# A change to a kernel

A Trainium2 kernel in raw Bass. Each change is traced through the code before it is run; then its result is given, and at the end why.

## The inputs

From the reference program:

~~~python
kernel_name = 'mk_metaformer_d1_conv_nhwc256_r2_f0bee3'
~~~

The reference program's inputs, by name, type and shape:

~~~text
x: float32 [4, 56, 56, 128]
L0_conv_w_reduce: float32 [128, 32]
L0_conv_gamma: float32 [32]
L0_conv_beta: float32 [32]
L0_conv_mean: float32 [32]
L0_conv_var: float32 [32]
L0_conv_w_span: float32 [32, 784]
L0_conv_b_span: float32 [784]
L0_ffn_gate_w: float32 [128, 8]
L0_ffn_gate_b: float32 [8]
L0_ffn_W1: float32 [8, 128, 256]
L0_ffn_b1: float32 [8, 256]
L0_ffn_W2: float32 [8, 256, 128]
L0_ffn_b2: float32 [8, 128]
~~~

## The kernel

This version passes the check below. Parts that the changes do not touch are left out, as marked.

~~~python
from contextlib import ExitStack
import concourse.bass as bass
from concourse import mybir
F32 = mybir.dt.float32
F32R = mybir.dt.float32r
U32 = mybir.dt.uint32
ALU = mybir.AluOpType
ACT = mybir.ActivationFunctionType
AX = mybir.AxisListType
def metaformer_kernel(nc, x, w_reduce, gamma, beta, mean, var, w_span, b_span,
                      gate_w, gate_b, W1, b1, W2, b2, out):
    B, H, W, C = x.shape
    CR = w_reduce.shape[1]
    E = gate_w.shape[1]
    HID = W1.shape[2]
    K = 7
    PAD = K // 2
    G = w_span.shape[1] // (K * K)
    CG = C // G
    assert B == 4 and C == 128 and CR == 32 and HID == 2 * 128
    T = 2 * W
    R = 4
    N = R * T
    QN = H // R
    STEPS = 2 * R
    assert STEPS == E
    WP = W + 2 * PAD
    HP = H + 2 * PAD
    JS = [(0, 4), (4, 3)]
    FOLDS = [2, 2]
    ROWC = K * C
    KR = 3 * CR + 2
    LN1_EPS, LN2_EPS, BN_EPS = 1e-6, 1e-5, 1e-3
    def group(q, bo, d):
        return q + (bo + d) // 2, (bo + d) % 2
    def exists(q):
        return not isinstance(q, int) or 0 <= q < QN
    def some(value):
        return not isinstance(value, int) or value > 0
    ctx = ExitStack()
    with ctx:
        def sb(name, shape, dt=F32):
            return ctx.enter_context(nc.sbuf_tensor(name, shape, dt))
        def bank(name):
            return ctx.enter_context(nc.psum_tensor(name, [128, 512], F32))
        def sem(name):
            return ctx.enter_context(nc.semaphore(name))
        ident = sb("ident", [128, 128])
        minus_half = sb("minus_half", [128, R])
        wred3 = sb("wred3", [128, 3 * CR])
        bn_in = sb("bn_in", [3 * CR, 4])
        bn_ve = sb("bn_ve", [3 * CR, 1])
        bn_rs = sb("bn_rs", [3 * CR, 1])
        bn_scale = sb("bn_scale", [3 * CR, 1])
        bn_ms = sb("bn_ms", [3 * CR, 1])
        bn_bias = sb("bn_bias", [3 * CR, 1])
        wk = sb("wk", [KR, K * K * G], F32R)
        wk_lo = sb("wk_lo", [KR, K * K * G], F32R)
        w1_hi = sb("w1_hi", [128, E * HID], F32R)
        w1_lo = sb("w1_lo", [128, E * HID], F32R)
        b1_t = sb("b1_t", [128, E * 2])
        w2_t = sb("w2_t", [128, E * 2 * C])
        b2_rows = sb("b2_rows", [R * E, R * C])
        gate_raw = sb("gate_raw", [128, E])
        gate_hi = sb("gate_hi", [128, E], F32R)
        gate_lo = sb("gate_lo", [128, E], F32R)
        gate_bias = sb("gate_bias", [128, R * E])
# ... lines 68 to 81 left out
        prod = [sb(f"prod{i}", [128, JS[i % 2][1] * ROWC]) for i in range(4)]
        convT = sb("convT", [128, N])
        x_res = [sb(f"x_res{i}", [128, R * C]) for i in range(2)]
        t_row = sb("t_row", [128, R * C])
# ... lines 86 to 107 left out
        cw = [sb(f"cw{i}", [128, R * E]) for i in range(2)]
        cwT = sb("cwT", [R * E, T])
        hT = [[sb(f"hT{i}{f}", [128, N]) for f in range(2)] for i in range(2)]
        acc = [sb(f"acc{i}", [128, R * C]) for i in range(2)]
        kg_bank = [bank("kg0"), bank("kg1")]
        conv_bank = bank("conv")
        misc = bank("misc")
        h_bank = [bank("h0"), bank("h1")]
        y_bank = [bank("y0"), bank("y1")]
        consts_in = sem("consts_in")
        wk_row_in = sem("wk_row_in")
        x_in_loaded = [sem(f"x_in_loaded{i}") for i in range(2)]
        stage_loaded = [sem(f"stage_loaded{i}") for i in range(2)]
        x_res_loaded = [sem(f"x_res_loaded{i}") for i in range(2)]
        out_stored = [sem(f"out_stored{i}") for i in range(2)]
        pool_const = sem("pool_const")
        bn_step = sem("bn_step")
        bn_pow = sem("bn_pow")
        bn_ready = sem("bn_ready")
        split_step = sem("split_step")
        wk_lo_ready = sem("wk_lo_ready")
        ln1_step = sem("ln1_step")
        mv1_ready = sem("mv1_ready")
        pow1_done = sem("pow1_done")
        rstd1_ready = sem("rstd1_ready")
# ... lines 133 to 145 left out
        t_done = sem("t_done")
# ... lines 147 to 159 left out
        cw_ready = sem("cw_ready")
        cwT_done = sem("cwT_done")
        cwT_ready = sem("cwT_ready")
        b2_done = sem("b2_done")
        acc_init = sem("acc_init")
        h_ready = sem("h_ready")
        gelu_done = sem("gelu_done")
        y_done = sem("y_done")
        acc_done = sem("acc_done")
        wk_raw = prod[1][0:KR, 0:K * K * G]
        w1_raw = prod[0][:, 0:E * HID]
        N_CONSTS = (3 + 12 + 5) + (2 + R + 2 + 2 + R)
        block = ctx.enter_context(nc.Block())
        def image_rows(dram, row, bo, bi):
            return dram[2 * bo + bi, bass.ds(row, R), :, :].rearrange("h w c -> w h c")
        def half_rows(tile, bi):
            return tile[bi:T:2, :].rearrange("w (h c) -> w h c", c=C)
        def shifted(tile, r, j):
            lo = 2 * (r * WP + 2 * PAD - j)
            return tile[:, lo:lo + T]
        def interior(tile):
            return tile.rearrange("p (r w) -> p r w", w=2 * WP)[:, :, 2 * PAD:2 * PAD + T]
        @block.sync
        def _(sp):
            def at(value):
                return value if isinstance(value, int) else sp.snap(value)
            def load_x(row, bo):
                for bi in range(2):
                    sp.dma_start(half_rows(x_in[bo], bi), image_rows(x, row, bo, bi)).then_inc(x_in_loaded[bo], 16)
            def load_stage(q, bo):
                n = 2 * q + bo
                lo = at((bo * HP + PAD) * C + R * C * q)
                if some(n - 1):
                    sp.wait_ge(xt_done, n - 1)
                sp.dma_start(stage[bo][0:T, :], xn[0:T, bass.ds(lo, R * C)]) \
                    .then_inc(stage_loaded[bo], 16)
            def slot(q, bo):
                ql, bl = group(q, bo, 3)
                qx, bx = group(q, bo, 1)
                if exists(qx):
                    row = at(R * ql)
                    sp.wait_ge(xn_ready, 2 * q + bo + 2)
                if exists(ql):
                    load_x(row, bl)
                if exists(qx):
                    load_stage(qx, bx)
                qp, bp = group(q, bo, -1)
                if exists(qp):
                    n = 2 * qp + bp
                    row = at(R * qp)
                    if some(n - 1):
                        sp.wait_ge(t_done, n - 1)
                    for bi in range(2):
                        sp.dma_start(half_rows(x_res[bp], bi), image_rows(x, row, bp, bi)) \
                            .then_inc(x_res_loaded[bp], 16)
                qo, bo_ = group(q, bo, -3)
                if exists(qo):
                    store(qo, bo_)
            def store(q, bo):
                row = at(R * q)
                sp.wait_ge(acc_done, E * (2 * q + bo + 1))
                for bi in (1, 0):
                    sp.dma_start(image_rows(out, row, bo, bi), half_rows(acc[bo], bi)).then_inc(out_stored[bo], 16)
            load_x(0, 0)
            load_x(0, 1)
            for c in range(3):
                sp.dma_start(wred3[:, c * CR:(c + 1) * CR], w_reduce).then_inc(consts_in, 16)
                for v, a in enumerate((gamma, beta, mean, var)):
                    sp.dma_start(bn_in[c * CR:(c + 1) * CR, v:v + 1], a.rearrange("(p a) -> p a", a=1)) \
                        .then_inc(consts_in, 16)
            for c in range(3):
                sp.dma_start(wk_raw[c * CR:(c + 1) * CR, :], w_span).then_inc(consts_in, 16)
            for c in range(2):
                sp.dma_start(wk_raw[3 * CR + c:3 * CR + c + 1, :], b_span.rearrange("(a n) -> a n", a=1)) \
                    .then_inc(consts_in, 16)
            sp.wait_ge(xn_ready, 1)
            load_x(R, 0)
            load_stage(0, 0)
            sp.wait_ge(wk_lo_ready, 1)
            sp.dma_start(wk[KR - 1:KR, :].bitcast(F32), wk_lo[KR - 1:KR, :].bitcast(F32)).then_inc(wk_row_in, 16)
            for q in range(2):
                slot(q, 0)
                slot(q, 1)
            with sp.Fori(2, QN - 2) as q:
                slot(q, 0)
                slot(q, 1)
            for q in range(QN - 2, QN + 1):
                slot(q, 0)
                slot(q, 1)
            store(QN - 1, 1)
            for bo in range(2):
                sp.wait_ge(out_stored[bo], 32 * QN)
        @block.gpsimd
        def _(pool):
            pool.memset(ident[:, :], 0.0).then_inc(pool_const, 1)
            pool.memset(minus_half[:, :], -0.5).then_inc(pool_const, 1)
            for i in range(2):
                pool.memset(rT[i][:, :].bitcast(F32), 0.0).then_inc(pool_const, 1)
            pool.memset(b2_rows[:, :], 0.0).then_inc(pool_const, 1)
            for bo in range(2):
                for top_row in (0, PAD + H):
                    lo = (bo * HP + top_row) * C
                    pool.memset(xn[0:T, lo:lo + PAD * C], 0.0).then_inc(pool_const, 1)
            pool.wait_ge(pool_const, 9)
            pool.affine_select(out=ident[:, :], in_=ident[:, :], compare_op=ALU.not_equal, fill=1.0, base=0,
                               pattern=[[-1, 128]], channel_multiplier=1).then_inc(pool_const, 1)
            pool.wait_ge(pool_const, 10)
            for i in range(2):
                pool.memset(rT[i][3 * CR:KR, :].bitcast(F32), 1.0).then_inc(pool_const, 1)
            pool.wait_ge(pool_const, 12)
            for e in range(E):
                pool.memset(expert_no[:, e:R * E:E], float(e)).then_inc(pool_const, 1)
            pool.wait_ge(bn_step, 1)
            nc.gpsimd.tensor_tensor(bn_rs[:, :], bn_ve[:, :], minus_half[0:3 * CR, 0:1], ALU.pow).then_inc(bn_pow, 1)
            def rstd(n, ve, nm, rs, nb, mv_ready, pow_done, ready, used):
                pool.wait_ge(mv_ready, 2 * n + 2)
                if some(n):
                    pool.wait_ge(used, n)
                nc.gpsimd.tensor_tensor(rs[0:T, :], ve[0:T, :], minus_half[0:T, :], ALU.pow).then_inc(pow_done, 1)
                pool.wait_ge(pow_done, n + 1)
                nc.gpsimd.tensor_tensor(nb[0:T, :], nm[0:T, :], rs[0:T, :], ALU.mult).then_inc(ready, 1)
            def rstd1(q, bo):
                rstd(2 * q + bo, ve1, nm1, rs1, nb1, mv1_ready, pow1_done, rstd1_ready, xn_ready)
            def feat_lo(q, bo):
                n = 2 * q + bo
                pool.wait_ge(feat_read, 2 * n + 2)
                inside = interior(rT[bo][2 * CR:3 * CR, :])
                nc.gpsimd.tensor_tensor(inside, r_lin[2 * CR:3 * CR, :].rearrange("p (r w) -> p r w", w=T),
                                        inside.bitcast(F32), ALU.subtract).then_inc(feat_ready, 1)
                pool.wait_ge(feat_ready, n + 1)
            def folds(q, bo, u):
# ... lines 291 to 300 left out
            def slot(q, bo):
                for u in range(STEPS):
                    if exists(q):
                        folds(q, bo, u)
                    qp, bp = group(q, bo, -1)
                    if u == 2 and exists(qp):
                        rstd(2 * qp + bp, ve2, nm2, rs2, nb2, mv2_ready, pow2_done, rstd2_ready, tn_ready)
                    ql, bl = group(q, bo, 3)
                    if u == 3 and exists(ql):
                        rstd1(ql, bl)
                    qx, bx = group(q, bo, 1)
                    if u == 4 and exists(qx):
                        pool.wait_ge(folds_done, STEPS * (2 * q + bo) + u + 1)
                        feat_lo(qx, bx)
            for d in range(3):
                rstd1(*group(0, 0, d))
                if d == 0:
                    pool.wait_ge(rstd1_ready, 1)
                    feat_lo(0, 0)
            for q in range(2):
# ... lines 321 to 327 left out
                slot(q, 1)
        @block.scalar
        def _(act):
            act.dma_start(w1_raw.rearrange("p (e h) -> p e h", e=E), W1.rearrange("e d h -> d e h")) \
                .then_inc(consts_in, 16)
            act.dma_start(gate_raw[:, :], gate_w).then_inc(consts_in, 16)
            for r in range(R):
                act.dma_start(gate_bias[0:T, r * E:(r + 1) * E], gate_b.partition_broadcast(T)) \
                    .then_inc(consts_in, 16)
            with nc.allow_non_contiguous_dma(reason="2048 bias values, once"):
                for f in range(2):
                    act.dma_start(b1_t[:, f:2 * E:2], b1[:, f * 128:(f + 1) * 128].rearrange("e p -> p e")) \
                        .then_inc(consts_in, 16)
            for f in range(2):
                act.dma_start(w2_t[:, :].rearrange("p (e f c) -> p e f c", e=E, f=2)[:, :, f, :],
                              W2[:, f * 128:(f + 1) * 128, :].rearrange("e p c -> p e c")).then_inc(consts_in, 16)
            act.wait_ge(pool_const, 9)
            for r in range(R):
                act.dma_start(b2_rows[r * E:(r + 1) * E, r * C:(r + 1) * C], b2).then_inc(consts_in, 16)
            def apply1(q, bo):
                n = 2 * q + bo
                act.wait_ge(rstd1_ready, n + 1)
                for r in range(R):
                    ins = act.activation(xn[0:T, bass.ds((bo * HP + PAD + r) * C + R * C * q, C)],
                                         x_in[bo][0:T, r * C:(r + 1) * C], ACT.Identity,
                                         bias=nb1[0:T, r:r + 1], scale=rs1[0:T, r:r + 1])
                ins.then_inc(xn_ready, 1)
            def take_xnT(q, bo):
                n = 2 * q + bo
                act.wait_ge(xt_done, n + 1)
                if some(n):
                    act.wait_ge(feat_done, n)
                act.activation(xnT[:, :], misc[:, 0:N], ACT.Copy).then_inc(xnT_ready, 1)
            def features(q, bo):
                n = 2 * q + bo
                act.wait_ge(feat_done, n + 1)
                if some(n - 1):
                    act.wait_ge(kg_ready, STEPS * (n - 1))
                if some(n):
                    act.wait_ge(feat_ready, n)
                act.activation(interior(rT[bo][0:3 * CR, :]),
                               misc[0:3 * CR, 0:N].rearrange("p (r w) -> p r w", w=T),
                               ACT.Relu, bias=bn_bias[:, :], scale=bn_scale[:, :]).then_inc(feat_read, 1)
                act.activation(r_lin[2 * CR:3 * CR, :], misc[2 * CR:3 * CR, 0:N], ACT.Relu,
                               bias=bn_bias[2 * CR:3 * CR, :], scale=bn_scale[2 * CR:3 * CR, :]) \
                    .then_inc(feat_read, 1)
# ... lines 374 to 380 left out
            def apply2(q, bo):
                n = 2 * q + bo
                act.wait_ge(rstd2_ready, n + 1)
                if some(n):
                    act.wait_ge(tnT_done, n)
                for r in range(R):
                    ins = act.activation(tn[0:T, r * C:(r + 1) * C], t_row[0:T, r * C:(r + 1) * C], ACT.Identity,
                                         bias=nb2[0:T, r:r + 1], scale=rs2[0:T, r:r + 1])
                ins.then_inc(tn_ready, 1)
            def take_tn_hi(q, bo):
                n = 2 * q + bo
                act.wait_ge(tnT_done, n + 1)
                if some(n - 1):
                    act.wait_ge(h_ready, 2 * E * (n - 1))
                act.activation(tn_hi[bo][:, :], misc[:, 0:N], ACT.Copy).then_inc(tn_hi_ready, 1)
            def exps(q, bo):
                n = 2 * q + bo
                act.wait_ge(shift_ready, n + 1)
                if some(n):
                    act.wait_ge(cw_ready, n)
                act.activation(ex[0:T, :], lshift[0:T, :], ACT.Exp).then_inc(ex_ready, 1)
            def gelus(q, bo, e):
                m = E * (2 * q + bo) + e
                for f in range(2):
                    act.wait_ge(h_ready, 2 * m + f + 1)
                    if some(m - 1):
                        act.wait_ge(y_done, m - 1)
                    act.activation(hT[e % 2][f][:, :], h_bank[f][:, 0:N], ACT.Gelu,
                                   bias=b1_t[:, 2 * e + f:2 * e + f + 1]).then_inc(gelu_done, 1)
            def slot(q, bo):
                for u in range(STEPS):
                    qe, be = group(q, bo, -2)
                    if exists(qe):
                        gelus(qe, be, u)
                    ql, bl = group(q, bo, 3)
                    qx, bx = group(q, bo, 1)
                    qp, bp = group(q, bo, -1)
                    if u == 1 and exists(qx):
                        take_xnT(qx, bx)
                    if u == 1 and exists(qp):
                        take_conv(qp, bp)
                    if u == 3 and exists(qx):
                        features(qx, bx)
                    if u == 3 and exists(qp):
                        apply2(qp, bp)
                    if u == 4 and exists(qp):
                        take_tn_hi(qp, bp)
                    if u == 4 and exists(ql):
                        apply1(ql, bl)
                    if u == 6 and exists(qp):
                        exps(qp, bp)
            for d in range(3):
                apply1(*group(0, 0, d))
                if d == 0:
                    take_xnT(0, 0)
                    act.wait_ge(bn_ready, 2)
                    act.wait_ge(pool_const, 20)
                    features(0, 0)
            act.wait_ge(consts_in, 16 * N_CONSTS)
            for q in range(2):
                slot(q, 0)
                slot(q, 1)
            with act.Fori(2, QN - 2) as q:
                slot(q, 0)
                slot(q, 1)
# ... lines 446 to 449 left out
        def _(dve):
            def moments(n, src, st, both, diff, var_in, sq, ve, nm, eps, step, ready, used):
                for r in range(R):
                    ins = dve.bn_stats(st[0:T, r, :], src[0:T, r * C:(r + 1) * C])
                ins.then_inc(step, 1)
                dve.wait_ge(step, 3 * n + 1)
                nc.vector.tensor_tensor(both[0:T], st[0:T, :, 0:3], st[0:T, :, 3:6], ALU.add)
                nc.vector.tensor_tensor(diff[0:T, :], st[0:T, :, 1], st[0:T, :, 4], ALU.subtract).then_inc(step, 1)
                dve.wait_ge(step, 3 * n + 2)
                if some(n):
# ... lines 460 to 466 left out
            def moments1(q, bo):
                dve.wait_ge(x_in_loaded[bo], 32 * q + 32)
                moments(2 * q + bo, x_in[bo], st1, *mv1, ve1, nm1, LN1_EPS, ln1_step, mv1_ready, rstd1_ready)
            def products(q, bo, u):
                m = STEPS * (2 * q + bo) + u
                r, half = u // 2, u % 2
                jn = JS[half][1]
                if u == 0:
                    qn, _ = group(q, bo, 2)
                    dve.wait_ge(xn_ready, 2 * q + bo + 3 if exists(qn) else 2 * QN)
                dve.wait_ge(kg_ready, m + 1)
                if some(m - 3):
                    dve.wait_ge(conv_done, m - 3)
                xs = xn[0:T, bass.ds((bo * HP + r) * C + R * C * q, ROWC)]
                xs = xs.rearrange("p (a b) -> p a b", b=CG).unsqueeze(1).to_broadcast([T, jn, K * G, CG])
                ks = kg_bank[half][0:T, 0:jn * K * G].rearrange("p (j a) -> p j a", j=jn)
                ks = ks.unsqueeze(3).to_broadcast([T, jn, K * G, CG])
                po = prod[u % 4][0:T, :].rearrange("p (j a b) -> p j a b", j=jn, b=CG)
                nc.vector.tensor_tensor(po, ks, xs, ALU.mult).then_inc(prod_done, 1)
            def add_expert(q, bo, e):
                m = E * (2 * q + bo) + e
                dve.wait_ge(y_done, m + 1)
                if e == 0:
                    dve.wait_ge(acc_init, 2 * q + bo + 1)
                else:
                    dve.wait_ge(acc_done, m)
                for r in range(R):
                    rows = acc[bo][0:T, r * C:(r + 1) * C]
                    ins = dve.scalar_tensor_tensor(out=rows, in0=y_bank[e % 2][0:T, r * C:(r + 1) * C],
                                                   scalar=cw[bo][0:T, r * E + e:r * E + e + 1], in1=rows,
                                                   op0=ALU.mult, op1=ALU.add)
                ins.then_inc(acc_done, 1)
            def start_acc(q, bo):
                n = 2 * q + bo
                dve.wait_ge(b2_done, n + 1)
                dve.wait_ge(t_done, n + 1)
                if some(q):
                    dve.wait_ge(out_stored[bo], 32 * q)
                nc.vector.tensor_tensor(acc[bo][0:T, :], misc[0:T, 0:R * C], t_row[0:T, :], ALU.add) \
                    .then_inc(acc_init, 1)
            def residual(q, bo):
                n = 2 * q + bo
                dve.wait_ge(back_done, n + 1)
                dve.wait_ge(x_res_loaded[bo], 32 * q + 32)
                if some(n):
                    dve.wait_ge(acc_init, n)
                    dve.wait_ge(tn_ready, n)
                nc.vector.tensor_tensor(t_row[0:T, :], misc[0:T, 0:R * C], x_res[bo][0:T, :], ALU.add) \
                    .then_inc(t_done, 1)
                dve.wait_ge(t_done, n + 1)
                moments(n, t_row, st2, *mv2, ve2, nm2, LN2_EPS, ln2_step, mv2_ready, rstd2_ready)
            def take_tn_lo(q, bo):
                dve.wait_ge(tn_hi_ready, 2 * q + bo + 1)
                nc.vector.tensor_tensor(tn_lo[bo][:, :], misc[:, 0:N], tn_hi[bo][:, :].bitcast(F32), ALU.subtract) \
                    .then_inc(tn_lo_ready, 1)
            def per_row(tile):
                return tile[0:T, :].rearrange("p (r e) -> p r e", e=E)
            def spread(tile):
                return tile.to_broadcast([T, R, E])
            SOFT = 9
# ... lines 527 to 538 left out
            def top2_weights(q, bo):
# ... lines 540 to 554 left out
                dve.wait_ge(soft_step, SOFT * n + 7)
                nc.vector.tensor_tensor(eqs[0:T, :], eq0[0:T, :], eq1[0:T, :], ALU.add).then_inc(soft_step, 1)
                nc.vector.tensor_tensor(per_row(exk), per_row(ex), spread(erec[0:T, :].unsqueeze(2)),
                                        ALU.mult).then_inc(soft_step, 1)
                dve.wait_ge(soft_step, SOFT * n + 9)
                nc.vector.tensor_tensor(cw[bo][0:T, :], exk[0:T, :], eqs[0:T, :], ALU.mult).then_inc(cw_ready, 1)
            def take_cwT(q, bo):
                n = 2 * q + bo
                dve.wait_ge(cwT_done, n + 1)
                if some(n):
                    dve.wait_ge(b2_done, n)
                dve.tensor_copy(cwT[:, :], misc[0:R * E, 0:T]).then_inc(cwT_ready, 1)
            def slot(q, bo):
                for u in range(STEPS):
                    if exists(q):
                        products(q, bo, u)
                    qe, be = group(q, bo, -3 if u == 0 else -2)
                    if exists(qe):
                        add_expert(qe, be, (u - 1) % E)
                    qg, bg = group(q, bo, -2)
                    if u == 0 and exists(qg):
                        start_acc(qg, bg)
                    qp, bp = group(q, bo, -1)
                    ql, bl = group(q, bo, 3)
                    if u == 3 and exists(ql):
                        moments1(ql, bl)
                    if not exists(qp):
                        continue
                    if u == 2:
                        residual(qp, bp)
                    if u == 4:
                        take_tn_lo(qp, bp)
                    if u == 5:
                        shift_logits(qp, bp)
                    if u == 6:
                        top2_weights(qp, bp)
                    if u == 7:
                        take_cwT(qp, bp)
            moments1(0, 0)
            dve.wait_ge(consts_in, 16 * N_CONSTS)
            dve.tensor_scalar(bn_ve[:, :], bn_in[:, 3:4], BN_EPS, None, ALU.add).then_inc(bn_step, 1)
            wk_order = wk_raw.rearrange("p (g i j) -> p j i g", g=G, i=K)
            for j in range(K):
                dve.tensor_copy(wk[:, j * K * G:(j + 1) * K * G].rearrange("p (i g) -> p i g", g=G),
                                wk_order[:, j, :, :]).then_inc(split_step, 1)
            dve.wait_ge(split_step, K)
            for j in range(K):
                part = slice(j * K * G, (j + 1) * K * G)
                ins = nc.vector.tensor_tensor(wk_lo[:, part].rearrange("p (i g) -> p i g", g=G), wk_order[:, j, :, :],
                                              wk[:, part].bitcast(F32).rearrange("p (i g) -> p i g", g=G),
                                              ALU.subtract)
            ins.then_inc(wk_lo_ready, 1)
            dve.wait_ge(wk_lo_ready, 1)
            dve.tensor_copy(wk[CR:2 * CR, :], wk_lo[CR:2 * CR, :].bitcast(F32)).then_inc(split_step, 1)
            dve.wait_ge(bn_pow, 1)
            nc.vector.tensor_tensor(bn_scale[:, :], bn_rs[:, :], bn_in[:, 0:1], ALU.mult).then_inc(bn_ready, 1)
            dve.wait_ge(bn_ready, 1)
            nc.vector.tensor_tensor(bn_ms[:, :], bn_scale[:, :], bn_in[:, 2:3], ALU.mult).then_inc(bn_step, 1)
            dve.wait_ge(bn_step, 2)
            nc.vector.tensor_tensor(bn_bias[:, :], bn_in[:, 1:2], bn_ms[:, :], ALU.subtract).then_inc(bn_ready, 1)
            moments1(0, 1)
            dve.tensor_copy(w1_hi[:, :], w1_raw).then_inc(split_step, 1)
            dve.tensor_copy(gate_hi[:, :], gate_raw[:, :]).then_inc(split_step, 1)
            dve.wait_ge(split_step, K + 3)
            nc.vector.tensor_tensor(w1_lo[:, :], w1_raw, w1_hi[:, :].bitcast(F32), ALU.subtract).then_inc(split_step, 1)
            nc.vector.tensor_tensor(gate_lo[:, :], gate_raw[:, :], gate_hi[:, :].bitcast(F32), ALU.subtract) \
                .then_inc(split_step, 1)
            moments1(1, 0)
            dve.wait_ge(split_step, K + 5)
            dve.wait_ge(pool_const, 20)
            for q in range(2):
                slot(q, 0)
                slot(q, 1)
            with dve.Fori(2, QN - 2) as q:
                slot(q, 0)
                slot(q, 1)
            for q in range(QN - 2, QN + 1):
                slot(q, 0)
                slot(q, 1)
            add_expert(QN - 1, 1, E - 1)
        @block.tensor
        def _(pe):
            ident_row = ident[0:T, 0:T]
            def transpose_in(q, bo):
                n = 2 * q + bo
                pe.wait_ge(stage_loaded[bo], 16 * q + 16)
                if some(n):
                    pe.wait_ge(feat_read, 2 * n)
                if some(n - 2):
                    pe.wait_ge(acc_init, n - 2)
                for r in range(R):
                    mm = pe.transpose(misc[:, r * T:(r + 1) * T], stage[bo][0:T, r * C:(r + 1) * C], ident_row)
                mm.then_inc(xt_done, 1)
            def reduce_channels(q, bo):
                n = 2 * q + bo
                pe.wait_ge(xnT_ready, n + 1)
                if some(n - 1):
                    pe.wait_ge(t_done, n - 1)
                pe.matmul(misc[0:3 * CR, 0:N], wred3[:, :], xnT[:, :], start=True, stop=True) \
                    .then_inc(feat_done, 1)
            def kernels(q, bo, u):
                m = STEPS * (2 * q + bo) + u
                r, half = u // 2, u % 2
                if u == 0:
                    pe.wait_ge(feat_ready, 2 * q + bo + 1)
                if some(m - 1):
                    pe.wait_ge(prod_done, m - 1)
                j0, jn = JS[half]
                for j in range(j0, j0 + jn):
                    mm = pe.matmul(kg_bank[half][0:T, (j - j0) * K * G:(j - j0 + 1) * K * G],
                                   shifted(rT[bo], r, j), wk[:, j * K * G:(j + 1) * K * G],
                                   start=True, stop=True)
                mm.then_inc(kg_ready, 1)
# ... lines 668 to 684 left out
            def transpose_back(q, bo):
# ... lines 686 to 688 left out
                if exists(qx):
                    pe.wait_ge(xnT_ready, n + 3)
                else:
                    pe.wait_ge(acc_init, n)
                for r in range(R):
                    mm = pe.transpose(misc[0:T, r * C:(r + 1) * C], convT[:, r * T:(r + 1) * T], ident[:, :])
                mm.then_inc(back_done, 1)
# ... lines 696 to 718 left out
            def expert_bias(q, bo):
                pe.wait_ge(cwT_ready, 2 * q + bo + 1)
                for r in range(R):
                    mm = pe.matmul(misc[0:T, r * C:(r + 1) * C], cwT[:, :], b2_rows[:, r * C:(r + 1) * C],
                                   start=True, stop=True)
                mm.then_inc(b2_done, 1)
            def expert_in(q, bo, e):
                m = E * (2 * q + bo) + e
                if e == 0:
                    pe.wait_ge(tn_lo_ready, 2 * q + bo + 1)
                for f in range(2):
                    if some(m):
                        pe.wait_ge(gelu_done, 2 * m - 1 + f)
                    at = slice(e * HID + f * 128, e * HID + (f + 1) * 128)
                    to = h_bank[f][:, 0:N]
                    pe.matmul(to, w1_hi[:, at], tn_hi[bo][:, :], start=True, stop=False)
                    pe.matmul(to, w1_hi[:, at], tn_lo[bo][:, :], start=False, stop=False)
                    pe.matmul(to, w1_lo[:, at], tn_hi[bo][:, :], start=False, stop=True).then_inc(h_ready, 1)
            def expert_out(q, bo, e):
                m = E * (2 * q + bo) + e
                pe.wait_ge(gelu_done, 2 * m + 2)
                if some(m - 1):
                    pe.wait_ge(acc_done, m - 1)
                for r in range(R):
                    for f in range(2):
                        mm = pe.matmul(y_bank[e % 2][0:T, r * C:(r + 1) * C], hT[e % 2][f][:, r * T:(r + 1) * T],
                                       w2_t[:, (2 * e + f) * C:(2 * e + f + 1) * C], start=(f == 0), stop=(f == 1))
                mm.then_inc(y_done, 1)
            def slot(q, bo):
                qx, bx = group(q, bo, 1)
                qp, bp = group(q, bo, -1)
                qe, be = group(q, bo, -2)
                for u in range(STEPS):
                    qk, bk = (q, bo) if u < STEPS - 1 else (qx, bx)
                    if exists(qk):
                        kernels(qk, bk, (u + 1) % STEPS)
                    if exists(qe):
                        expert_in(qe, be, u)
                    if u == 0 and exists(qe):
                        expert_bias(qe, be)
                    if u == 1 and exists(qx):
                        transpose_in(qx, bx)
                    if u == 2 and exists(qp):
                        transpose_back(qp, bp)
                    if u == 3 and exists(qx):
                        reduce_channels(qx, bx)
                    if u == 4 and exists(qp):
                        transpose_tn(qp, bp)
                    if u == 5 and exists(qp):
                        gate(qp, bp)
                    if u == 7 and exists(qp):
                        transpose_cw(qp, bp)
                    qc, bc = (qp, bp) if u < 2 else (q, bo)
                    if exists(qc):
                        gather_taps(qc, bc, (u - 2) % STEPS)
                    if exists(qe):
                        expert_out(qe, be, u)
            pe.wait_ge(pool_const, 20)
            pe.wait_ge(consts_in, 16 * N_CONSTS)
            transpose_in(0, 0)
            reduce_channels(0, 0)
            pe.wait_ge(split_step, K + 5)
            pe.wait_ge(wk_row_in, 16)
            kernels(0, 0, 0)
            for q in range(2):
                slot(q, 0)
                slot(q, 1)
            with pe.Fori(2, QN - 2) as q:
                slot(q, 0)
                slot(q, 1)
# ... lines 789 to 791 left out
_INS = ['x', 'L0_conv_w_reduce', 'L0_conv_gamma', 'L0_conv_beta', 'L0_conv_mean', 'L0_conv_var', 'L0_conv_w_span',
        'L0_conv_b_span', 'L0_ffn_gate_w', 'L0_ffn_gate_b', 'L0_ffn_W1', 'L0_ffn_b1', 'L0_ffn_W2', 'L0_ffn_b2']
_OUTS = [((4, 56, 56, 128), 'float32')]
def kernel(**inputs):
# ... lines 796 to 801 left out
    for name in _INS:
        a = _np.ascontiguousarray(inputs[name])
        arrays[f"in_{name}_dram"] = a
        args.append(nc.dram_tensor(f"in_{name}_dram", a.shape, _mybir.dt.from_np(a.dtype), kind="ExternalInput").ap())
    for i, (shape, dtype) in enumerate(_OUTS):
        dt = _mybir.dt.from_np(_np.dtype(dtype))
        args.append(nc.dram_tensor(f"out_{i}_dram", shape, dt, kind="ExternalOutput").ap())
# ... lines 809 to 813 left out
~~~

## The check

Each version is built for the chip and then run in the instruction-level simulator with its race detector on. The run must end, and the outputs must be finite and agree with the reference within bounds. A version can fail by a data race, a semaphore race, a deadlock, NaN or inf, wrong values, a read of memory that it has not written, or a refusal by the build. The simulator fills memory that was never written with NaN and refuses most reads of bytes that still belong to an earlier tile.

## Change 1, to the kernel above

~~~diff
--- before.py
+++ after.py
@@ -31,8 +31,12 @@
     ROWC = K * C
     KR = 3 * CR + 2
     LN1_EPS, LN2_EPS, BN_EPS = 1e-6, 1e-5, 1e-3
+    LAG_IN, LAG_OUT, LAG_ADD = 13, 14, 15
     def group(q, bo, d):
         return q + (bo + d) // 2, (bo + d) % 2
+    def expert_at(q, bo, u, lag):
+        d, e = divmod(u - lag, STEPS)
+        return (*group(q, bo, d), e)
     def exists(q):
         return not isinstance(q, int) or 0 <= q < QN
     def some(value):
@@ -56,6 +60,7 @@
         bn_bias = sb("bn_bias", [3 * CR, 1])
         wk = sb("wk", [KR, K * K * G], F32R)
         wk_lo = sb("wk_lo", [KR, K * K * G], F32R)
+        w1_raw = sb("w1_raw", [128, E * HID])
         w1_hi = sb("w1_hi", [128, E * HID], F32R)
         w1_lo = sb("w1_lo", [128, E * HID], F32R)
         b1_t = sb("b1_t", [128, E * 2])
@@ -114,7 +119,8 @@
         misc = bank("misc")
         h_bank = [bank("h0"), bank("h1")]
         y_bank = [bank("y0"), bank("y1")]
-        consts_in = sem("consts_in")
+        feature_in = sem("feature_in")
+        expert_in_sb = sem("expert_in_sb")
         wk_row_in = sem("wk_row_in")
         x_in_loaded = [sem(f"x_in_loaded{i}") for i in range(2)]
         stage_loaded = [sem(f"stage_loaded{i}") for i in range(2)]
@@ -126,6 +132,8 @@
         bn_ready = sem("bn_ready")
         split_step = sem("split_step")
         wk_lo_ready = sem("wk_lo_ready")
+        w1_hi_ready = sem("w1_hi_ready")
+        experts_split = sem("experts_split")
         ln1_step = sem("ln1_step")
         mv1_ready = sem("mv1_ready")
         pow1_done = sem("pow1_done")
@@ -161,14 +169,15 @@
         cwT_done = sem("cwT_done")
         cwT_ready = sem("cwT_ready")
         b2_done = sem("b2_done")
-        acc_init = sem("acc_init")
+        b2_added = sem("b2_added")
         h_ready = sem("h_ready")
         gelu_done = sem("gelu_done")
         y_done = sem("y_done")
+        y_weighed = sem("y_weighed")
         acc_done = sem("acc_done")
         wk_raw = prod[1][0:KR, 0:K * K * G]
-        w1_raw = prod[0][:, 0:E * HID]
-        N_CONSTS = (3 + 12 + 5) + (2 + R + 2 + 2 + R)
+        N_FEATURE = 3 + 4
+        N_EXPERT = 3 + 2 + 2 + R
         block = ctx.enter_context(nc.Block())
         def image_rows(dram, row, bo, bi):
             return dram[2 * bo + bi, bass.ds(row, R), :, :].rearrange("h w c -> w h c")
@@ -212,31 +221,45 @@
                     for bi in range(2):
                         sp.dma_start(half_rows(x_res[bp], bi), image_rows(x, row, bp, bi)) \
                             .then_inc(x_res_loaded[bp], 16)
-                qo, bo_ = group(q, bo, -3)
+                qo, bo_ = group(q, bo, -2)
                 if exists(qo):
                     store(qo, bo_)
+            def load_weights():
+                sp.dma_start(w1_raw[:, :].rearrange("p (e h) -> p e h", e=E), W1.rearrange("e d h -> d e h")) \
+                    .then_inc(expert_in_sb, 16)
+                sp.dma_start(gate_raw[:, :], gate_w).then_inc(expert_in_sb, 16)
+                sp.dma_start(gate_bias[0:T, :].rearrange("p (r e) -> p r e", e=E),
+                             gate_b.partition_broadcast(T).unsqueeze(1).to_broadcast([T, R, E])) \
+                    .then_inc(expert_in_sb, 16)
+                with nc.allow_non_contiguous_dma(reason="2048 bias values, once"):
+                    for f in range(2):
+                        sp.dma_start(b1_t[:, f:2 * E:2], b1[:, f * 128:(f + 1) * 128].rearrange("e p -> p e")) \
+                            .then_inc(expert_in_sb, 16)
+                for f in range(2):
+                    sp.dma_start(w2_t[:, :].rearrange("p (e f c) -> p e f c", e=E, f=2)[:, :, f, :],
+                                 W2[:, f * 128:(f + 1) * 128, :].rearrange("e p c -> p e c")) \
+                        .then_inc(expert_in_sb, 16)
+                sp.wait_ge(pool_const, 9)
+                for r in range(R):
+                    sp.dma_start(b2_rows[r * E:(r + 1) * E, r * C:(r + 1) * C], b2).then_inc(expert_in_sb, 16)
             def store(q, bo):
                 row = at(R * q)
                 sp.wait_ge(acc_done, E * (2 * q + bo + 1))
                 for bi in (1, 0):
                     sp.dma_start(image_rows(out, row, bo, bi), half_rows(acc[bo], bi)).then_inc(out_stored[bo], 16)
             load_x(0, 0)
+            sp.dma_start(wk_raw[0:3 * CR, :].rearrange("(a p) n -> a p n", a=3),
+                         w_span.unsqueeze(0).to_broadcast([3, CR, K * K * G])).then_inc(feature_in, 16)
+            sp.dma_start(wk_raw[3 * CR:KR, :], b_span.partition_broadcast(2)).then_inc(feature_in, 16)
+            sp.dma_start(wred3[:, :].rearrange("p (a d) -> p a d", a=3),
+                         w_reduce.unsqueeze(1).to_broadcast([128, 3, CR])).then_inc(feature_in, 16)
             load_x(0, 1)
-            for c in range(3):
-                sp.dma_start(wred3[:, c * CR:(c + 1) * CR], w_reduce).then_inc(consts_in, 16)
-                for v, a in enumerate((gamma, beta, mean, var)):
-                    sp.dma_start(bn_in[c * CR:(c + 1) * CR, v:v + 1], a.rearrange("(p a) -> p a", a=1)) \
-                        .then_inc(consts_in, 16)
-            for c in range(3):
-                sp.dma_start(wk_raw[c * CR:(c + 1) * CR, :], w_span).then_inc(consts_in, 16)
-            for c in range(2):
-                sp.dma_start(wk_raw[3 * CR + c:3 * CR + c + 1, :], b_span.rearrange("(a n) -> a n", a=1)) \
-                    .then_inc(consts_in, 16)
             sp.wait_ge(xn_ready, 1)
             load_x(R, 0)
             load_stage(0, 0)
             sp.wait_ge(wk_lo_ready, 1)
             sp.dma_start(wk[KR - 1:KR, :].bitcast(F32), wk_lo[KR - 1:KR, :].bitcast(F32)).then_inc(wk_row_in, 16)
+            load_weights()
             for q in range(2):
                 slot(q, 0)
                 slot(q, 1)
@@ -246,7 +269,6 @@
             for q in range(QN - 2, QN + 1):
                 slot(q, 0)
                 slot(q, 1)
-            store(QN - 1, 1)
             for bo in range(2):
                 sp.wait_ge(out_stored[bo], 32 * QN)
         @block.gpsimd
@@ -328,22 +350,10 @@
                 slot(q, 1)
         @block.scalar
         def _(act):
-            act.dma_start(w1_raw.rearrange("p (e h) -> p e h", e=E), W1.rearrange("e d h -> d e h")) \
-                .then_inc(consts_in, 16)
-            act.dma_start(gate_raw[:, :], gate_w).then_inc(consts_in, 16)
-            for r in range(R):
-                act.dma_start(gate_bias[0:T, r * E:(r + 1) * E], gate_b.partition_broadcast(T)) \
-                    .then_inc(consts_in, 16)
-            with nc.allow_non_contiguous_dma(reason="2048 bias values, once"):
-                for f in range(2):
-                    act.dma_start(b1_t[:, f:2 * E:2], b1[:, f * 128:(f + 1) * 128].rearrange("e p -> p e")) \
-                        .then_inc(consts_in, 16)
-            for f in range(2):
-                act.dma_start(w2_t[:, :].rearrange("p (e f c) -> p e f c", e=E, f=2)[:, :, f, :],
-                              W2[:, f * 128:(f + 1) * 128, :].rearrange("e p c -> p e c")).then_inc(consts_in, 16)
-            act.wait_ge(pool_const, 9)
-            for r in range(R):
-                act.dma_start(b2_rows[r * E:(r + 1) * E, r * C:(r + 1) * C], b2).then_inc(consts_in, 16)
+            for v, a in enumerate((gamma, beta, mean, var)):
+                act.dma_start(bn_in[:, v:v + 1].rearrange("(a p) n -> a p n", a=3),
+                              a.rearrange("(p a) -> p a", a=1).unsqueeze(0).to_broadcast([3, CR, 1])) \
+                    .then_inc(feature_in, 16)
             def apply1(q, bo):
                 n = 2 * q + bo
                 act.wait_ge(rstd1_ready, n + 1)
@@ -399,6 +409,15 @@
                 if some(n):
                     act.wait_ge(cw_ready, n)
                 act.activation(ex[0:T, :], lshift[0:T, :], ACT.Exp).then_inc(ex_ready, 1)
+            def weigh(q, bo, e):
+                m = E * (2 * q + bo) + e
+                act.wait_ge(y_done, m + 1)
+                if e == 0:
+                    act.wait_ge(cw_ready, 2 * q + bo + 1)
+                for r in range(R):
+                    rows = y_bank[e % 2][0:T, r * C:(r + 1) * C]
+                    ins = act.activation(rows, rows, ACT.Copy, scale=cw[bo][0:T, r * E + e:r * E + e + 1])
+                ins.then_inc(y_weighed, 1)
             def gelus(q, bo, e):
                 m = E * (2 * q + bo) + e
                 for f in range(2):
@@ -409,12 +428,17 @@
                                    bias=b1_t[:, 2 * e + f:2 * e + f + 1]).then_inc(gelu_done, 1)
             def slot(q, bo):
                 for u in range(STEPS):
-                    qe, be = group(q, bo, -2)
-                    if exists(qe):
-                        gelus(qe, be, u)
                     ql, bl = group(q, bo, 3)
                     qx, bx = group(q, bo, 1)
                     qp, bp = group(q, bo, -1)
+                    if u == 6 and exists(qp):
+                        exps(qp, bp)
+                    qe, be, e = expert_at(q, bo, u, LAG_IN)
+                    if exists(qe):
+                        gelus(qe, be, e)
+                    qe, be, e = expert_at(q, bo, u, LAG_ADD)
+                    if exists(qe):
+                        weigh(qe, be, e)
                     if u == 1 and exists(qx):
                         take_xnT(qx, bx)
                     if u == 1 and exists(qp):
@@ -427,8 +451,6 @@
                         take_tn_hi(qp, bp)
                     if u == 4 and exists(ql):
                         apply1(ql, bl)
-                    if u == 6 and exists(qp):
-                        exps(qp, bp)
             for d in range(3):
                 apply1(*group(0, 0, d))
                 if d == 0:
@@ -436,10 +458,12 @@
                     act.wait_ge(bn_ready, 2)
                     act.wait_ge(pool_const, 20)
                     features(0, 0)
-            act.wait_ge(consts_in, 16 * N_CONSTS)
-            for q in range(2):
-                slot(q, 0)
-                slot(q, 1)
+            slot(0, 0)
+            act.wait_ge(expert_in_sb, 16 * N_EXPERT)
+            act.activation(w1_hi[:, :], w1_raw[:, :], ACT.Copy).then_inc(w1_hi_ready, 1)
+            slot(0, 1)
+            slot(1, 0)
+            slot(1, 1)
             with act.Fori(2, QN - 2) as q:
                 slot(q, 0)
                 slot(q, 1)
@@ -485,31 +509,29 @@
                 nc.vector.tensor_tensor(po, ks, xs, ALU.mult).then_inc(prod_done, 1)
             def add_expert(q, bo, e):
                 m = E * (2 * q + bo) + e
-                dve.wait_ge(y_done, m + 1)
+                dve.wait_ge(y_weighed, m + 1)
+                if e == 0 and some(q):
+                    dve.wait_ge(out_stored[bo], 32 * q)
                 if e == 0:
-                    dve.wait_ge(acc_init, 2 * q + bo + 1)
+                    dve.wait_ge(t_done, 2 * q + bo + 1)
                 else:
                     dve.wait_ge(acc_done, m)
-                for r in range(R):
-                    rows = acc[bo][0:T, r * C:(r + 1) * C]
-                    ins = dve.scalar_tensor_tensor(out=rows, in0=y_bank[e % 2][0:T, r * C:(r + 1) * C],
-                                                   scalar=cw[bo][0:T, r * E + e:r * E + e + 1], in1=rows,
-                                                   op0=ALU.mult, op1=ALU.add)
-                ins.then_inc(acc_done, 1)
-            def start_acc(q, bo):
+                if e == E - 1:
+                    dve.wait_ge(b2_added, 2 * q + bo + 1)
+                nc.vector.tensor_tensor(acc[bo][0:T, :], y_bank[e % 2][0:T, :],
+                                        (t_row if e == 0 else acc[bo])[0:T, :], ALU.add).then_inc(acc_done, 1)
+            def add_b2(q, bo):
                 n = 2 * q + bo
                 dve.wait_ge(b2_done, n + 1)
-                dve.wait_ge(t_done, n + 1)
-                if some(q):
-                    dve.wait_ge(out_stored[bo], 32 * q)
-                nc.vector.tensor_tensor(acc[bo][0:T, :], misc[0:T, 0:R * C], t_row[0:T, :], ALU.add) \
-                    .then_inc(acc_init, 1)
+                dve.wait_ge(acc_done, E * n + 2)
+                nc.vector.tensor_tensor(acc[bo][0:T, :], misc[0:T, 0:R * C], acc[bo][0:T, :], ALU.add) \
+                    .then_inc(b2_added, 1)
             def residual(q, bo):
                 n = 2 * q + bo
                 dve.wait_ge(back_done, n + 1)
                 dve.wait_ge(x_res_loaded[bo], 32 * q + 32)
                 if some(n):
-                    dve.wait_ge(acc_init, n)
+                    dve.wait_ge(acc_done, E * (n - 1) + 1)
                     dve.wait_ge(tn_ready, n)
                 nc.vector.tensor_tensor(t_row[0:T, :], misc[0:T, 0:R * C], x_res[bo][0:T, :], ALU.add) \
                     .then_inc(t_done, 1)
@@ -568,12 +590,12 @@
                 for u in range(STEPS):
                     if exists(q):
                         products(q, bo, u)
-                    qe, be = group(q, bo, -3 if u == 0 else -2)
+                    qe, be, e = expert_at(q, bo, u, LAG_ADD)
                     if exists(qe):
-                        add_expert(qe, be, (u - 1) % E)
+                        add_expert(qe, be, e)
                     qg, bg = group(q, bo, -2)
                     if u == 0 and exists(qg):
-                        start_acc(qg, bg)
+                        add_b2(qg, bg)
                     qp, bp = group(q, bo, -1)
                     ql, bl = group(q, bo, 3)
                     if u == 3 and exists(ql):
@@ -591,7 +613,7 @@
                     if u == 7:
                         take_cwT(qp, bp)
             moments1(0, 0)
-            dve.wait_ge(consts_in, 16 * N_CONSTS)
+            dve.wait_ge(feature_in, 16 * N_FEATURE)
             dve.tensor_scalar(bn_ve[:, :], bn_in[:, 3:4], BN_EPS, None, ALU.add).then_inc(bn_step, 1)
             wk_order = wk_raw.rearrange("p (g i j) -> p j i g", g=G, i=K)
             for j in range(K):
@@ -613,25 +635,27 @@
             dve.wait_ge(bn_step, 2)
             nc.vector.tensor_tensor(bn_bias[:, :], bn_in[:, 1:2], bn_ms[:, :], ALU.subtract).then_inc(bn_ready, 1)
             moments1(0, 1)
-            dve.tensor_copy(w1_hi[:, :], w1_raw).then_inc(split_step, 1)
+            moments1(1, 0)
+            dve.wait_ge(split_step, K + 1)
+            dve.wait_ge(pool_const, 20)
+            slot(0, 0)
+            dve.wait_ge(expert_in_sb, 16 * N_EXPERT)
             dve.tensor_copy(gate_hi[:, :], gate_raw[:, :]).then_inc(split_step, 1)
-            dve.wait_ge(split_step, K + 3)
-            nc.vector.tensor_tensor(w1_lo[:, :], w1_raw, w1_hi[:, :].bitcast(F32), ALU.subtract).then_inc(split_step, 1)
+            dve.wait_ge(w1_hi_ready, 1)
+            nc.vector.tensor_tensor(w1_lo[:, :], w1_raw[:, :], w1_hi[:, :].bitcast(F32), ALU.subtract) \
+                .then_inc(experts_split, 1)
+            dve.wait_ge(split_step, K + 2)
             nc.vector.tensor_tensor(gate_lo[:, :], gate_raw[:, :], gate_hi[:, :].bitcast(F32), ALU.subtract) \
-                .then_inc(split_step, 1)
-            moments1(1, 0)
-            dve.wait_ge(split_step, K + 5)
-            dve.wait_ge(pool_const, 20)
-            for q in range(2):
-                slot(q, 0)
-                slot(q, 1)
+                .then_inc(experts_split, 1)
+            slot(0, 1)
+            slot(1, 0)
+            slot(1, 1)
             with dve.Fori(2, QN - 2) as q:
                 slot(q, 0)
                 slot(q, 1)
             for q in range(QN - 2, QN + 1):
                 slot(q, 0)
                 slot(q, 1)
-            add_expert(QN - 1, 1, E - 1)
         @block.tensor
         def _(pe):
             ident_row = ident[0:T, 0:T]
@@ -641,7 +665,7 @@
                 if some(n):
                     pe.wait_ge(feat_read, 2 * n)
                 if some(n - 2):
-                    pe.wait_ge(acc_init, n - 2)
+                    pe.wait_ge(b2_added, n - 2)
                 for r in range(R):
                     mm = pe.transpose(misc[:, r * T:(r + 1) * T], stage[bo][0:T, r * C:(r + 1) * C], ident_row)
                 mm.then_inc(xt_done, 1)
@@ -689,7 +713,7 @@
                 if exists(qx):
                     pe.wait_ge(xnT_ready, n + 3)
                 else:
-                    pe.wait_ge(acc_init, n)
+                    pe.wait_ge(b2_added, n)
                 for r in range(R):
                     mm = pe.transpose(misc[0:T, r * C:(r + 1) * C], convT[:, r * T:(r + 1) * T], ident[:, :])
                 mm.then_inc(back_done, 1)
@@ -747,15 +771,16 @@
             def slot(q, bo):
                 qx, bx = group(q, bo, 1)
                 qp, bp = group(q, bo, -1)
-                qe, be = group(q, bo, -2)
+                qg, bg = group(q, bo, -2)
                 for u in range(STEPS):
                     qk, bk = (q, bo) if u < STEPS - 1 else (qx, bx)
                     if exists(qk):
                         kernels(qk, bk, (u + 1) % STEPS)
+                    qe, be, e = expert_at(q, bo, u, LAG_IN)
                     if exists(qe):
-                        expert_in(qe, be, u)
-                    if u == 0 and exists(qe):
-                        expert_bias(qe, be)
+                        expert_in(qe, be, e)
+                    if u == 0 and exists(qg):
+                        expert_bias(qg, bg)
                     if u == 1 and exists(qx):
                         transpose_in(qx, bx)
                     if u == 2 and exists(qp):
@@ -771,18 +796,22 @@
                     qc, bc = (qp, bp) if u < 2 else (q, bo)
                     if exists(qc):
                         gather_taps(qc, bc, (u - 2) % STEPS)
+                    qe, be, e = expert_at(q, bo, u, LAG_OUT)
                     if exists(qe):
-                        expert_out(qe, be, u)
+                        expert_out(qe, be, e)
             pe.wait_ge(pool_const, 20)
-            pe.wait_ge(consts_in, 16 * N_CONSTS)
+            pe.wait_ge(feature_in, 16 * N_FEATURE)
             transpose_in(0, 0)
             reduce_channels(0, 0)
-            pe.wait_ge(split_step, K + 5)
+            pe.wait_ge(split_step, K + 1)
             pe.wait_ge(wk_row_in, 16)
             kernels(0, 0, 0)
-            for q in range(2):
-                slot(q, 0)
-                slot(q, 1)
+            slot(0, 0)
+            slot(0, 1)
+            pe.wait_ge(expert_in_sb, 16 * N_EXPERT)
+            pe.wait_ge(experts_split, 2)
+            slot(1, 0)
+            slot(1, 1)
             with pe.Fori(2, QN - 2) as q:
                 slot(q, 0)
                 slot(q, 1)
~~~

### Trace

1. The hunks in order.
   - The lags 13, 14 and 15 and `expert_at` are new.
   - `w1_raw` becomes its own [128, 2048] fp32 tile and leaves `prod[0]`.
   - `consts_in` splits into `feature_in` and `expert_in_sb`. `w1_hi_ready`, `experts_split` and `y_weighed` are new, and `acc_init` becomes `b2_added`.
   - SP: `store` moves from distance -3 to -2, `load_weights` is added, the broadcast loads are merged, and the trailing `store` is dropped.
   - ACT: `bn_in` loads, `weigh` on `y_bank`, `exps` moved earlier, `w1_hi` written.
   - DVE: `add_expert` rewritten, `start_acc` becomes `add_b2`, the residual wait changes, the startup is reordered, and the last `add_expert` is dropped.
   - PE: `b2_added` waits, experts placed by lag, startup waits moved.

2. Schedule, with n = 2q+bo.
   - Lag 13: u=5 gives divmod(-8, 8) = (-1, 0), so experts 0..2 of group n-1 enter at u=5..7. At u=0..4, experts 3..7 of n-2 enter.
   - Lag 14: expert 0 of n-1 at u=6; u=0 gives expert 2 of n-2.
   - Lag 15: expert 0 of n-1 at u=7; u=0..6 gives experts 1..7 of n-2.
   - The last slot, n = 2·QN+1, reaches group 2·QN-1 expert 7 at u=6, so the dropped trailing add and store are both covered by slots.

3. Counts of constants. `feature_in` gets three loads from SP and four from ACT, 7 = `N_FEATURE`. `expert_in_sb` gets 1+1+1+2+2+4 = 11 = `3 + 2 + 2 + R`. Both are waited only at their totals, so a mixed DMA completion cannot satisfy a wait early. `split_step` has K copies and the row copy (K+1 = 8), then `gate_hi` makes K+2; these match the waits.

4. Does PE read `w1_hi`, `w1_lo` or `w2_t` before its late waits? In slot(0,1), u=5, `expert_in(0,0,0)` runs, while `pe.wait_ge(experts_split, 2)` stands after that slot. `expert_in` first executes `pe.wait_ge(tn_lo_ready, 2 * q + bo + 1)`, that is 1. DVE increments it at u=4 of its slot(0,1), behind the `w1_lo` and `gate_lo` writes and behind the `w1_hi_ready` wait. Strict FIFO on DVE carries those writes. `gate` comes after `expert_in` at u=5 (its body is left out). `expert_out` at u=6 waits `gelu_done`, and ACT had waited all of `expert_in_sb` before slot(0,1). The ordering is transitive and closes.

5. `w1_hi` is written by an ACT Copy into F32R, and DVE reads its bits after `w1_hi_ready`. `w1_raw` is no longer in `prod[0]`, so products in slot(0,0) cannot overwrite it. `wk_raw` still lies in `prod[1]`; the DVE waits `wk_lo_ready` and `split_step` K+1 come before `products(0,0,1)`. The extra space is 8 KiB per partition, and the full total cannot be formed from the printed lines.

6. The merged load `wk_raw[0:3 * CR, :].rearrange("(a p) n -> a p n", a=3)` has a non-leading SBUF dimension p stepping whole partitions; `bn_in` is alike. The DMA page of the Trainium skill warns that the DGE takes the partition from dim 0 only, and that such a pattern builds and mis-addresses on silicon. Whether the simulator follows that is not settled by the code. This stays an open risk of wrong or unwritten values.

7. `weigh` reads and writes `y_bank[e % 2]` in place in fp32, which is legal for ScalarE in PSUM. It waits `y_done` m+1, and for e=0 `cw_ready`. DVE waits `y_weighed` m+1 before reading. PE refills a bank only after `acc_done` m-1, the add of expert m-2. No two engines meet in that bank.

8. Is there a cycle? ACT at slot n, u=1: `gelus` for expert 4 of n-2 waits `h_ready` from PE slot n u=1, then `weigh` for expert 2 waits an `expert_out` from PE slot n u=0. PE `kernels` waits older products and, when its own u is 0, `feat_ready`. SP's `store(n-2)` waits DVE slot n u=6, and the loads behind it serve slot n+1. For n=2, DVE `add_expert` of group 1 expert 0 skips `out_stored` since q=0; for n=3 it waits 32 on `out_stored[0]`, met by the store of group 0 in SP slot 2. No cycle appears.

9. `t_row`: residual n waits `acc_done` ≥ 8(n-1)+1, the expert-0 add of group n-1, its last reader. For n=1 that is 1. This closes. The `misc` bank: `transpose_in` of group n+1 waits `b2_added` ≥ n-1, which is the `add_b2` of group n-2. This closes too.

10. Now the accumulator. DVE in slot n=2:
   - u=0: `products(0)`, `add_expert(0,0,1)` (acc_done becomes 2), then `add_b2`, which waits `b2_done` 1 and `acc_done` 2 and writes `acc[0]`, incrementing only `b2_added`.
   - u=1: `products(1)`, then `add_expert(0,0,2)`, with m=2. It waits `y_weighed` 3 and `acc_done` 2, then reads and writes `acc[0]`.
   `acc_done` 2 was reached before `add_b2` began. The wait on `b2_added` is under `if e == E - 1`, five experts later.

11. Could another wait order it through a different engine? `y_weighed` 3 needs ACT `weigh` of expert 2, after `gelus` of expert 4. That needs PE `expert_in` of expert 4 at u=1, whose preceding `kernels(n, 2)` waits `prod_done` 8n+1, the product issued before `add_b2`. PE's `transpose_in`, which does wait `b2_added`, follows that `expert_in` at u=1. `expert_out` of expert 2 sits at PE u=0 and waits `acc_done` m-1 = 1. `products(n, 1)` needs kernels from PE u=0. No printed chain runs from `add_b2` to expert 2's add. Expert 3's add is ordered, since its `expert_out` follows `transpose_in`.

12. Does DVE queue order suffice? The VectorE page of the Trainium skill says the DRAIN does not make a same-engine read-after-write safe; a semaphore or one intervening DVE op removes the stale read. In middle slots `products(n, 1)` intervenes. At slot n = 2·QN, `exists(q)` is false, so `add_b2` at u=0 is followed directly by `add_expert` of expert 2 at u=1, with nothing between. Other DVE dependencies here carry a wait, such as `dve.wait_ge(acc_done, m)` and `dve.wait_ge(t_done, n + 1)`.

13. Weighing. The unordered pair on `acc[bo]`, `add_b2` then `add_expert` with e=2, is met from slot(1,0) on and depends on no left-out line. The partition-split DMA could surface earlier as wrong data, but only if the simulator mis-addresses it. The forecast is a data race report on `acc`, with some chance that the detector accepts same-engine order.

Verdict before the run: it fails with a data race (chance of passing: 23 in 100).

### Result

The version was refused by the build.

~~~text
AssertionError: Cannot rearrange SBTensorHandle or PSumTensorHandle across different partitions
  line 838, in kernel: metaformer_kernel(nc, *args)
  line 191, in metaformer_kernel: @block.sync
  line 251, in _: sp.dma_start(wk_raw[0:3 * CR, :].rearrange("(a p) n -> a p n", a=3),
~~~

## Trying a fix

Step 6 named the fault: line 251, the `"(a p) n -> a p n"` rearrange of `wk_raw`, splits partitions, and the build refuses that; the `bn_in` loads share it. Separate 32-partition loads make `N_FEATURE` 17. Step 10's unordered `add_b2` and expert-2 add need the `b2_added` wait moved forward.

~~~diff
--- before.py
+++ after.py
@@ -177,5 +177,5 @@
         acc_done = sem("acc_done")
         wk_raw = prod[1][0:KR, 0:K * K * G]
-        N_FEATURE = 3 + 4
+        N_FEATURE = (3 + 1 + 1) + 3 * 4
         N_EXPERT = 3 + 2 + 2 + R
         block = ctx.enter_context(nc.Block())
@@ -249,6 +249,6 @@
                     sp.dma_start(image_rows(out, row, bo, bi), half_rows(acc[bo], bi)).then_inc(out_stored[bo], 16)
             load_x(0, 0)
-            sp.dma_start(wk_raw[0:3 * CR, :].rearrange("(a p) n -> a p n", a=3),
-                         w_span.unsqueeze(0).to_broadcast([3, CR, K * K * G])).then_inc(feature_in, 16)
+            for c in range(3):
+                sp.dma_start(wk_raw[c * CR:(c + 1) * CR, :], w_span).then_inc(feature_in, 16)
             sp.dma_start(wk_raw[3 * CR:KR, :], b_span.partition_broadcast(2)).then_inc(feature_in, 16)
             sp.dma_start(wred3[:, :].rearrange("p (a d) -> p a d", a=3),
@@ -352,7 +352,7 @@
         def _(act):
             for v, a in enumerate((gamma, beta, mean, var)):
-                act.dma_start(bn_in[:, v:v + 1].rearrange("(a p) n -> a p n", a=3),
-                              a.rearrange("(p a) -> p a", a=1).unsqueeze(0).to_broadcast([3, CR, 1])) \
-                    .then_inc(feature_in, 16)
+                for c in range(3):
+                    act.dma_start(bn_in[c * CR:(c + 1) * CR, v:v + 1], a.rearrange("(p a) -> p a", a=1)) \
+                        .then_inc(feature_in, 16)
             def apply1(q, bo):
                 n = 2 * q + bo
@@ -517,5 +517,5 @@
                 else:
                     dve.wait_ge(acc_done, m)
-                if e == E - 1:
+                if e == 2:
                     dve.wait_ge(b2_added, 2 * q + bo + 1)
                 nc.vector.tensor_tensor(acc[bo][0:T, :], y_bank[e % 2][0:T, :],
~~~

Both partition splits are gone, and three plus one plus one plus twelve loads match 17. Expert 2 is the first add after `add_b2`, so its wait orders all later adds and cannot deadlock. The message came after the tiles were entered, so their space likely fits. The remaining risk lies in the free-dimension broadcasts, `partition_broadcast(2)`, and a race in the new startup that the refusal hid. Chance of passing: 74 in 100.

The patched version passed the check.

The run confirms that the build accepts the separate slices and that 17 loads match `N_FEATURE`; the patched version was not run on a chip. The patch cures the refusal and gives up the merged `w_span` load and the merged `bn_in` loads; the merged `b_span` and `wred3` loads stay. "Step 6 named the fault" is too much: it named the line and expected it to build. That the `b2_added` wait "need[s]" moving is not proven, since no run tested that hunk alone.

## Why change 1 failed

The builder does not rearrange an SBUF or PSUM handle across partitions. That rule comes from the message. The DMA page of the Trainium skill agrees that the partition comes from dim 0 only, but says such a pattern builds; here the builder refuses it first. Splits of the free dimension, such as the one on `wred3`, are allowed. Before the change, each copy in `wk_raw` and `bn_in` had its own DMA into a plain partition slice.

On a chip. The build refuses this version, so no program exists and nothing reaches a chip.

The trace in hindsight. The verdict had the failure right and its kind wrong. Step 6 found the right line, then took from the page that such a pattern builds and asked only whether the simulator mis-addresses. It never asked whether the builder accepts `"(a p) n -> a p n"` on an SBUF handle. The printed code hinted at it: every printed on-chip rearrange in the passing kernel keeps the partition dimension whole, and the removed loads used one slice per copy. Step 13 then ranked a run-time race above the risk of mis-addressing, and weighed no refusal by the build.

The missing order of steps 10 to 12, `add_b2` before expert 2's add, was never run. The patched version does not have it: its wait on `b2_added` stands under `if e == 2`.

Step 11's reason for "Expert 3's add is ordered" is too broad. In slots 2·QN-1, 2·QN and 2·QN+1 `exists(qx)` is false, so `transpose_in` and its wait are absent.

Step 4 rested on DVE queue order for `w1_lo`. The patched version keeps PE's wait on `experts_split` after `slot(0, 1)`, and it passed, so the check accepts that placement.

To carry over. When several DMAs into partition slices are merged into one, check that no rearrange of the SBUF side splits or moves its partition dimension. Settle whether the build accepts it before weighing any race.
